# A change to a kernel

A Trainium2 kernel in raw Bass for eight cores. Each change is traced through the code before it is run; then its result is given, and at the end why.

## The kernel

This version passes the check below.

~~~python
import numpy as np
import concourse.bass as bass
import concourse.mybir as mybir
from concourse.bass_utils import run_bass_kernel_spmd
F32 = mybir.dt.float32
BF16 = mybir.dt.bfloat16
AF = mybir.ActivationFunctionType
ALU = mybir.AluOpType
AX = mybir.AxisListType
D = 1024
T = 4096
NCH = 8
HEADS = 8
KEXP = 8
KR = 512
TILE = 512
NT = T // TILE
EPS_LN = 1e-5
EPS_RMS = 1e-6
def _pack_cm(m):
    r, c = m.shape
    return np.ascontiguousarray(
        m.reshape(r // 128, 128, c).transpose(1, 0, 2).reshape(128, -1))
def _tiles(xb):
    return np.ascontiguousarray(
        xb.reshape(NT, TILE, NCH, 128).transpose(0, 3, 2, 1).reshape(NT * 128, NCH * TILE))
def _host_prep(inp):
    g = {k: np.asarray(v, dtype=np.float32) for k, v in inp.items()}
    w = {}
    xs = [_tiles(g["L0_attn_x"][b]) for b in range(8)]
    w["wqkvT"] = _pack_cm(np.ascontiguousarray(g["L0_attn_w_qkv"].T))
    w["woutT"] = _pack_cm(np.ascontiguousarray(g["L0_attn_w_out"].T))
    w["WQ"] = _pack_cm(g["L0_ffn_W_Q"])
    w["WK"] = _pack_cm(g["L0_ffn_W_K"])
    w["WIN"] = _pack_cm(g["L0_ffn_W_inv"])
    w["WINT"] = _pack_cm(np.ascontiguousarray(g["L0_ffn_W_inv"].T))
    w["R1T"] = _pack_cm(np.ascontiguousarray(g["L0_ffn_router_w1"].T))
    w["WOT"] = _pack_cm(np.ascontiguousarray(g["L0_ffn_W_O"].T))
    for name, key in (("Vf", "V_fwd"), ("Wf", "W_fwd"), ("Vix", "W_inv_exp"), ("Wiy", "V_inv")):
        w[name] = _pack_cm(g["L0_ffn_" + key].transpose(1, 0, 2).reshape(D, KR))
    u = np.concatenate([g["L0_ffn_U_fwd"].transpose(1, 0, 2).reshape(D, KR),
                        g["L0_ffn_U_inv"].transpose(1, 0, 2).reshape(D, KR)], axis=1)
    w["U"] = _pack_cm(u)
    w["bT"] = _pack_cm(np.concatenate([g["L0_ffn_b_fwd"].T, g["L0_ffn_b_inv"].T], axis=1))
    r2t = _pack_cm(np.ascontiguousarray(g["L0_ffn_router_w2"].T)).reshape(128, NCH, KEXP)
    r2 = np.zeros((128, 2, NCH, 128), dtype=np.float32)
    r2[:, 0, :, 0:8] = r2t
    r2[:, 1, :, 8:16] = r2t
    w["R2"] = r2.reshape(128, -1)
    w["gamma"] = np.ascontiguousarray(g["L0_attn_norm_weight"].reshape(NCH, 128).T)
    w["r1b"] = np.ascontiguousarray(g["L0_ffn_router_b1"].reshape(NCH, 128).T)
    w["temp"] = np.ascontiguousarray(np.repeat(g["L0_attn_temperature"].reshape(8), 16).reshape(128, 1))
    w["r2b"] = np.ascontiguousarray(np.tile(g["L0_ffn_router_b2"].reshape(8), 2).reshape(16, 1))
    w["eb"] = np.ascontiguousarray(np.tile(g["L0_ffn_expert_bias"].reshape(8), 2).reshape(16, 1))
    alpha = g["L0_ffn_alpha_bi"].reshape(1)
    w["alpha"] = np.ascontiguousarray(np.repeat(alpha, 128).reshape(128, 1))
    w["alpha16"] = np.concatenate([np.ones(8, np.float32), np.repeat(alpha, 8)]).reshape(16, 1)
    w["ident"] = np.eye(128, dtype=np.float32)
    mask = np.full((128, 128), -30000.0, dtype=np.float32)
    for h in range(HEADS):
        mask[16 * h:16 * h + 16, 16 * h:16 * h + 16] = 0.0
    w["mask"] = mask
    nv = np.zeros((128, NT, 4, 2), dtype=np.float32)
    for blk in range(32):
        nv[:, blk // 4, blk % 4, :] = (1.0 / (blk * 128 + np.arange(128) + 1.0))[:, None]
    w["nvinv"] = nv.reshape(128, -1)
    esel = np.zeros((128, NCH, 128), dtype=np.float32)
    for kc in range(NCH):
        for p in range(128):
            esel[2 * kc + p // 64, kc, p] = 1.0
    w["Esel"] = esel.reshape(128, -1)
    return xs, w
FOLD = {"UO": 0, "hF": 16, "vF": 32, "M": 40, "hI": 56, "vI": 72, "C": 80, "BF": 88, "BI": 96, "end": 104}
def rch(ap_, c, w=TILE):
    return ap_[:, c * w:(c + 1) * w]
def vslot(s, what, k):
    first = 8 if s + 1 < NT else 0
    base = 40 * s
    if what == "proj":
        return base + k
    if what == "out":
        return base + first + 24 + k
    pair = first + (2 * k if k < 4 else 8 + 4 * (k - 4))
    if what == "yw":
        return base + pair
    if what == "xv":
        return base + pair + 1
    return base + first + 8 + 4 * (k // 2) + 2 + k % 2
def build_program():
    nc = bass.Bass("TRN2", target_bir_lowering=False)
    dx = nc.dram_tensor("xT", [NT * 128, NCH * TILE], F32, kind="ExternalInput").ap()
    dout = nc.dram_tensor("outT", [NT * 128, NCH * TILE], F32, kind="ExternalOutput").ap()
    dw = {}
    for name, shape in [
        ("wqkvT", [128, NCH * 384]), ("woutT", [128, 1024]),
        ("WQ", [128, NCH * D]), ("WK", [128, NCH * D]), ("WIN", [128, NCH * D]),
        ("WINT", [128, NCH * D]), ("R1T", [128, NCH * D]), ("WOT", [128, NCH * D]),
        ("U", [128, NCH * D]), ("bT", [128, NCH * 16]), ("R2", [128, 2 * NCH * 128]),
        ("Vf", [128, NCH * KR]), ("Wf", [128, NCH * KR]),
        ("Vix", [128, NCH * KR]), ("Wiy", [128, NCH * KR]),
        ("gamma", [128, 8]), ("r1b", [128, 8]), ("temp", [128, 1]),
        ("r2b", [16, 1]), ("eb", [16, 1]), ("alpha", [128, 1]), ("alpha16", [16, 1]),
        ("ident", [128, 128]), ("mask", [128, 128]), ("nvinv", [128, NT * 8]),
        ("Esel", [128, NCH * 128]),
    ]:
        dw[name] = nc.dram_tensor(name, shape, F32, kind="ExternalInput").ap()
    def sb(name, shape, dtype):
        return nc.alloc_sbuf_tensor(name, shape, dtype).ap()
    AhF = sb("AhF", [128, NCH * D], BF16)
    AhI = sb("AhI", [128, NCH * D], BF16)
    AvF = sb("AvF", [128, NCH * KR], BF16)
    AvI = sb("AvI", [128, NCH * KR], BF16)
    R1Tb = nc.alloc_sbuf_tensor("R1Tb", [128, NCH * D], BF16)
    Bfi = R1Tb.ap()
    R1Tb = R1Tb.ap()
    BF, BI = Bfi[:, 0:NCH * KR], Bfi[:, NCH * KR:2 * NCH * KR]
    UO = sb("UO", [128, NCH * D], BF16)
    vfm = sb("vfm", [128, T], BF16)
    WATb = sb("WATb", [128, D], BF16)
    R2b = sb("R2b", [128, 2 * NCH * 128], BF16)
    Eselb = sb("Eselb", [128, NCH * 128], BF16)
    bO = sb("bO", [128, D], BF16)
    wfm = sb("wfm", [128, TILE], BF16)
    m2b = sb("m2b", [128, TILE], F32)
    varb = sb("varb", [128, TILE], F32)
    ssb = [sb("ssb0", [128, TILE], F32), sb("ssb1", [128, TILE], F32)]
    bTb = sb("bTb", [128, NCH * 16], BF16)
    identb = sb("identb", [128, 128], BF16)
    identf = sb("identf", [128, 128], F32)
    nvinvS = sb("nvinvS", [128, NT * 8], F32)
    negid = sb("negid", [128, 128], BF16)
    invd = sb("invd", [128, 128], BF16)
    ones1F = sb("ones1F", [1, 128], F32)
    rkrow = sb("rkrow", [1, 128], F32)
    onesCol = sb("onesCol", [128, 1], F32)
    epsA = sb("epsA", [128, 1], F32)
    epsB = sb("epsB", [128, 1], F32)
    gammaS = sb("gammaS", [128, 8], F32)
    r1bS = sb("r1bS", [128, 8], F32)
    tempS = sb("tempS", [128, 1], F32)
    ethS = sb("ethS", [128, 1], F32)
    r2bS = sb("r2bS", [16, 1], F32)
    ebS = sb("ebS", [16, 1], F32)
    bias2 = sb("bias2", [16, 1], F32)
    alphaS = sb("alphaS", [128, 1], F32)
    alpha16 = sb("alpha16S", [16, 1], F32)
    nqk = sb("nqk", [128, 2 * NT], F32)
    sqn = sb("sqn", [128, 2], F32)
    rqk = sb("rqk", [128, 2], F32)
    sclq = sb("sclq", [128, 1], F32)
    smx1 = sb("smx1", [128, 1], F32)
    smx2 = sb("smx2", [128, 1], F32)
    carry = sb("carry", [128, NCH], F32)
    smxM = sb("smxM", [128, 8], F32)
    sumM = sb("sumM", [128, 8], F32)
    smxQ = sb("smxQ", [128, 8], F32)
    wts = sb("wts", [128, 64], BF16)
    SBUF_TOP = 229344
    base = (nc._sbuf_addr_for_side("left") + 31) // 32 * 32
    KB = 1024
    def at(name, shape, dtype, off):
        size = int(np.prod(shape[1:])) * mybir.dt.size(dtype)
        assert base + off + size <= SBUF_TOP, (name, base + off + size - SBUF_TOP)
        return nc.alloc_sbuf_tensor_at(name, shape, dtype, offset=base + off).ap()
    Ub = at("Ub", [128, NCH * D], BF16, 0)
    WINTb = at("WINTb", [128, NCH * D], BF16, 0)
    WINb = at("WINb", [128, NCH * D], BF16, 0)
    WOTb = at("WOTb", [128, NCH * D], BF16, 16 * KB)
    Vfb = at("Vfb", [128, NCH * KR], BF16, 16 * KB)
    Wiyb = at("Wiyb", [128, NCH * KR], BF16, 16 * KB)
    Vixb = at("Vixb", [128, NCH * KR], BF16, 24 * KB)
    Wfb = at("Wfb", [128, NCH * KR], BF16, 24 * KB)
    WQb = at("WQb", [128, NCH * D], BF16, 32 * KB)
    WKb = at("WKb", [128, NCH * D], BF16, 32 * KB)
    Mb = at("Mb", [128, NCH * D], BF16, 48 * KB)
    Cb = at("Cb", [128, NCH * KR], BF16, 48 * KB)
    x16 = [at(f"x16_{i}", [128, NCH * TILE], BF16, (48 + 8 * i) * KB) for i in range(4)]
    xsq = at("xsq", [128, NCH * TILE], BF16, 80 * KB)
    wqc = at("wqc", [128, NCH * 384], BF16, 88 * KB)
    wqf = at("wqf", [128, NCH * 384], F32, 36 * KB)
    qk = [at(f"qk{i}", [128, 2 * TILE], BF16, (32 + 2 * i) * KB) for i in range(2)]
    trs = [at(f"trs{i}", [128, 1024], BF16, (36 + 2 * i) * KB) for i in range(2)]
    nsqj = at("nsqj", [128, TILE], BF16, 40 * KB)
    woutb = at("woutb", [128, D], BF16, 48 * KB)
    maskS = at("maskS", [128, 128], F32, 50 * KB)
    simsb = at("simsb", [128, 128], F32, 51 * KB)
    colsb = at("colsb", [128, 128], F32, 52 * KB)
    Ab = at("Ab", [128, 128], BF16, 53 * KB)
    ybuf = [at("ybuf0", [128, NCH * TILE], F32, 64 * KB),
            at("ybuf1", [128, NCH * TILE], F32, 0),
            at("ybuf2", [128, NCH * TILE], F32, 16 * KB)]
    cumS = at("cumS", [128, NCH * TILE], F32, 32 * KB)
    P2 = at("P2", [128, NCH * TILE], BF16, 48 * KB)
    yn = [at("yn0", [128, NCH * TILE], BF16, 88 * KB), at("yn1", [128, NCH * TILE], BF16, 56 * KB)]
    ysq0 = at("ysq0", [128, NCH * TILE], BF16, 80 * KB)
    hsb = [at(f"hsb{i}", [128, TILE], BF16, (80 + i) * KB) for i in range(3)]
    lgsb = at("lgsb", [16, TILE], BF16, 83 * KB)
    bank = [nc.alloc_psum_tensor(f"pb{i}", [128, 512], F32).ap() for i in range(8)]
    bank16 = [x.bitcast(BF16) for x in bank]
    names = (
        "ld_wqkv", "ld_gamma", "ld_temp", "ld_mask", "ld_identf", "ld_r1b", "ld_r2b", "ld_eb",
        "ld_alpha", "ld_alpha16", "ld_nvinv", "ld_identb", "ld_wout", "ld_R2", "ld_Esel", "ld_bT",
        "ld_U", "ld_WOT", "ld_WQ", "ld_R1T", "ld_WINT", "ld_Vf", "ld_Vix", "ld_WIN", "ld_Wiy",
        "ld_WK", "ld_Wf", "x_in0", "x_in1", "x_in2", "x_in3", "y_in0", "y_in1", "y_in2", "out_st",
        "consts", "wq_g", "wq_mean", "wq_c", "a_negm", "a_msq", "a_sq", "a_m2", "a_var", "a_ln", "a_s",
        "a_qkv", "a_ev", "a_tr", "a_trs", "a_gram", "a_nsq",
        "eth", "n_sum", "n_sqrt", "n_max", "n_rec", "n_scl", "t_rk", "rk_row", "t_col", "colsb",
        "s_scale", "s_mask", "s_max", "s_exp", "s_sum", "s_rec", "s_A", "t_wat", "wat",
        "t_bO", "bO", "bias2", "fold_mm", "fold_a", "fold_v", "proj0", "res0",
        "cast", "sq", "negm", "msq", "m2", "var", "ln", "rstd", "cen", "norm",
        "h_mm", "gelu", "lg_mm", "lg_ev", "lt", "smax", "ssub", "sexp", "ssum", "srec", "snv", "wts",
        "wt", "wfm", "v_mm", "v_ev", "carry",
    )
    S = {n: nc.alloc_semaphore(n) for n in names}
    def tensor_program(e):
        def column_sums(t_bank, lhs, src, done):
            for c in range(NCH):
                i = e.matmul(bank[t_bank], lhs, rch(src, c), start=(c == 0), stop=(c == NCH - 1))
            i.then_inc(done, 1)
        def a_stats(t):
            b0 = 2 * (t % 2)
            e.wait_ge(S[f"x_in{t % 4}"], 16 * (t // 4 + 1))
            if t >= 2:
                e.wait_ge(S["a_var"], t - 1)
            column_sums(b0, negid, x16[t % 4], S["a_negm"])
            e.wait_ge(S["a_sq"], t + 1)
            column_sums(b0 + 1, invd, xsq, S["a_msq"])
        def a_qkv(t):
            for oc in range(3):
                g = 3 * t + oc
                if g >= 2:
                    e.wait_ge(S["a_ev"], g - 1)
                for c in range(NCH):
                    i = e.matmul(bank[4 + g % 2], wqc[:, c * 384 + oc * 128:c * 384 + (oc + 1) * 128],
                                 rch(x16[t % 4], c), start=(c == 0), stop=(c == NCH - 1))
                i.then_inc(S["a_qkv"], 1)
        def a_transpose(t):
            e.wait_ge(S["a_ev"], 3 * t + 2)
            if t >= 1:
                e.wait_ge(S["a_trs"], t)
            for k in range(4):
                e.transpose(bank16[6][:, k * 256:k * 256 + 128],
                            qk[t % 2][:, k * 128:(k + 1) * 128], identb)
                i = e.transpose(bank16[6][:, k * 256 + 128:k * 256 + 256],
                                qk[t % 2][:, TILE + k * 128:TILE + (k + 1) * 128], identb)
            i.then_inc(S["a_tr"], 1)
        def a_gram(t):
            e.wait_ge(S["a_trs"], t + 1)
            for k in range(4):
                i = e.matmul(bank[7][:, 0:128], trs[t % 2][:, k * 256:k * 256 + 128],
                             trs[t % 2][:, k * 256 + 128:k * 256 + 256],
                             start=(t == 0 and k == 0), stop=(t == NT - 1 and k == 3))
            i.then_inc(S["a_gram"], 1)
        e.wait_ge(S["consts"], 1)
        a_stats(0)
        e.wait_ge(S["wq_g"], NCH)
        for c in range(NCH):
            i = e.matmul(bank[4][:, 0:384], invd, wqc[:, c * 384:(c + 1) * 384], start=(c == 0),
                         stop=(c == NCH - 1))
        i.then_inc(S["wq_mean"], 1)
        a_stats(1)
        e.wait_ge(S["wq_c"], NCH)
        e.wait_ge(S["ld_identb"], 16)
        for t in range(NT):
            a_qkv(t)
            if t >= 1:
                a_gram(t - 1)
            if t + 2 < NT:
                a_stats(t + 2)
            a_transpose(t)
        a_gram(NT - 1)
        def fold_group(g, lhs, lw, lo, rhs, rw, ro):
            if g >= 4:
                e.wait_ge(S["fold_a" if g % 2 == 0 else "fold_v"], (g - 4) // 2 + 1)
            for c in range(NCH):
                i = e.matmul(bank[g % 4], lhs[:, c * lw + lo:c * lw + lo + 128],
                             rhs[:, c * rw + ro:c * rw + ro + 512], start=(c == 0),
                             stop=(c == NCH - 1))
            i.then_inc(S["fold_mm"], 1)
        def fold_wide(name, k0, k1, lhs, rhs):
            for k in range(k0, k1):
                fold_group(FOLD[name] + k, lhs, D, (k // 2) * 128, rhs, D, (k % 2) * 512)
        def fold_narrow(name, lhs, rhs):
            for k in range(NCH):
                fold_group(FOLD[name] + k, lhs, D, k * 128, rhs, KR, 0)
        e.wait_ge(S["a_var"], NT)
        e.wait_ge(S["ld_U"], 16)
        e.wait_ge(S["ld_WOT"], 16)
        fold_wide("UO", 0, 6, Ub, WOTb)
        e.wait_ge(S["n_rec"], 1)
        e.wait_ge(S["ld_identf"], 16)
        e.wait_ge(S["a_ev"], 3 * NT)
        e.transpose(bank[4][0:1, 0:128], rqk[:, 1:2], identf).then_inc(S["t_rk"], 1)
        fold_wide("UO", 6, 10, Ub, WOTb)
        e.wait_ge(S["rk_row"], 1)
        e.matmul(bank[5][:, 0:128], ones1F, rkrow, start=True, stop=True).then_inc(S["t_col"], 1)
        fold_wide("UO", 10, 16, Ub, WOTb)
        e.wait_ge(S["ld_bT"], 16)
        e.wait_ge(S["colsb"], 1)
        for half in range(2):
            for c in range(NCH):
                i = e.matmul(bank[4 + half][0:16, :], bTb[:, c * 16:(c + 1) * 16],
                             WOTb[:, c * D + half * 512:c * D + (half + 1) * 512], start=(c == 0),
                             stop=(c == NCH - 1))
            i.then_inc(S["t_bO"], 1)
        e.wait_ge(S["ld_WQ"], 16)
        e.wait_ge(S["ld_R1T"], 16)
        fold_wide("hF", 0, 2, WQb, R1Tb)
        e.wait_ge(S["s_A"], 1)
        e.wait_ge(S["ld_wout"], 16)
        for half in range(2):
            e.matmul(bank[6 + half], Ab, woutb[:, half * 512:(half + 1) * 512], start=True,
                     stop=True).then_inc(S["t_wat"], 1)
        fold_wide("hF", 2, 6, WQb, R1Tb)
        e.wait_ge(S["wat"], 2)
        e.wait_ge(S["bO"], 2)
        for oc in range(NCH):
            if oc >= 2:
                e.wait_ge(S["res0"], oc - 1)
            e.matmul(bank[4 + oc % 2], WATb[:, oc * 128:(oc + 1) * 128], vfm[:, 0:TILE], start=True,
                     stop=True).then_inc(S["proj0"], 1)
            fold_wide("hF", 6 + oc, 7 + oc, WQb, R1Tb)
        fold_wide("hF", 14, 16, WQb, R1Tb)
        e.wait_ge(S["ld_Vf"], 16)
        fold_narrow("vF", WQb, Vfb)
        e.wait_ge(S["ld_WINT"], 16)
        fold_wide("M", 0, 8, WINTb, WQb)
        e.wait_ge(S["cast"], NCH)
        column_sums(6, negid, yn[0], S["negm"])
        e.wait_ge(S["sq"], NCH)
        column_sums(7, invd, ysq0, S["msq"])
        fold_wide("M", 8, 16, WINTb, WQb)
        e.wait_ge(S["fold_a"], FOLD["hI"] // 2)
        e.wait_ge(S["fold_v"], FOLD["hI"] // 2)
        fold_wide("hI", 0, 16, Mb, R1Tb)
        e.wait_ge(S["ld_Vix"], 16)
        fold_narrow("vI", Mb, Vixb)
        e.wait_ge(S["ld_WIN"], 16)
        e.wait_ge(S["ld_Wiy"], 16)
        fold_narrow("C", WINb, Wiyb)
        e.wait_ge(S["ld_WK"], 16)
        e.wait_ge(S["ld_Wf"], 16)
        fold_narrow("BF", WKb, Wfb)
        e.wait_ge(S["fold_a"], FOLD["BF"] // 2)
        e.wait_ge(S["fold_v"], FOLD["BF"] // 2)
        fold_narrow("BI", WKb, Cb)
        def v_bank(g):
            if g >= 3:
                e.wait_ge(S["v_ev"], g - 2)
            return 3 + g % 3
        def h_group(s, br, jc):
            n = 16 * s + (8 if br else 0) + jc
            if n >= 2:
                e.wait_ge(S["gelu"], n - 1)
            w = AhI if br else AhF
            for c in range(NCH):
                i = e.matmul(bank[n % 2], w[:, c * D + jc * 128:c * D + (jc + 1) * 128],
                             rch(yn[s % 2], c), start=(c == 0), stop=(c == NCH - 1))
            i.then_inc(S["h_mm"], 1)
        def logits(s, k):
            n = 16 * s + k
            e.wait_ge(S["gelu"], n + 1)
            if k == 0 and s >= 1:
                e.wait_ge(S["wfm"], s)
            e.matmul(bank[2], rch(R2b, k, 128), hsb[n % 3], start=(k == 0),
                     stop=(k == 15)).then_inc(S["lg_mm"], 1)
        def proj(s, oc):
            k = v_bank(vslot(s - 1, "proj", oc))
            e.matmul(bank[k], WATb[:, oc * 128:(oc + 1) * 128], vfm[:, s * TILE:(s + 1) * TILE],
                     start=True, stop=True).then_inc(S["v_mm"], 1)
        def stats(s):
            e.wait_ge(S["cast"], NCH * (s + 1))
            e.wait_ge(S["norm"], NCH * s)
            column_sums(6, negid, yn[s % 2], S["negm"])
            e.wait_ge(S["sq"], NCH * (s + 1))
            column_sums(7, invd, P2, S["msq"])
        def branch_mm(s, what, kc):
            k = v_bank(vslot(s, what, kc))
            wide = (BF, BI) if what == "yw" else (AvF, AvI)
            w = wide[kc // 4]
            for c in range(NCH):
                i = e.matmul(bank[k], w[:, c * KR + (kc % 4) * 128:c * KR + (kc % 4 + 1) * 128],
                             rch(yn[s % 2], c), start=(c == 0), stop=(c == NCH - 1))
            i.then_inc(S["v_mm"], 1)
        def spread(s, kc):
            k = v_bank(vslot(s, "wr", kc))
            e.matmul(bank[k], rch(Eselb, kc, 128), wfm, start=True, stop=True).then_inc(S["v_mm"], 1)
        def out_group(s, dc):
            k = v_bank(vslot(s, "out", dc))
            e.matmul(bank[k], bO[:, dc * 128:(dc + 1) * 128], wfm, start=True, stop=False)
            for kc in range(NCH):
                if dc == 0:
                    e.wait_ge(S["v_ev"], vslot(s, "wr", kc) + 1)
                i = e.matmul(bank[k], UO[:, kc * D + dc * 128:kc * D + (dc + 1) * 128], rch(P2, kc),
                             start=False, stop=(kc == NCH - 1))
            i.then_inc(S["v_mm"], 1)
        e.wait_ge(S["ld_R2"], 16)
        e.wait_ge(S["ld_Esel"], 16)
        e.wait_ge(S["fold_a"], FOLD["end"] // 2)
        e.wait_ge(S["fold_v"], FOLD["end"] // 2)
        for s in range(NT):
            e.wait_ge(S["norm"], NCH * (s + 1))
            for jc in range(NCH):
                h_group(s, 0, jc)
                if jc >= 1:
                    logits(s, jc - 1)
                if s + 1 < NT:
                    proj(s + 1, jc)
            for jc in range(NCH):
                h_group(s, 1, jc)
                logits(s, 7 + jc)
            if s + 1 < NT:
                stats(s + 1)
            logits(s, 15)
            for kc in range(NCH):
                branch_mm(s, "yw", kc)
                branch_mm(s, "xv", kc)
                if kc == 0:
                    e.wait_ge(S["lg_ev"], s + 1)
                    for k in range(4):
                        i = e.transpose(bank16[2][:, k * 16:(k + 1) * 16],
                                        lgsb[:, k * 128:(k + 1) * 128], identb[0:16, 0:16])
                    i.then_inc(S["lt"], 1)
                if kc == 3:
                    e.wait_ge(S["wts"], s + 1)
                    for k in range(4):
                        i = e.transpose(bank16[2][0:16, k * 128:(k + 1) * 128],
                                        wts[:, k * 16:(k + 1) * 16], identb)
                    i.then_inc(S["wt"], 1)
                if kc == 4:
                    e.wait_ge(S["wfm"], s + 1)
                if kc >= 4:
                    spread(s, 2 * (kc - 4))
                    spread(s, 2 * (kc - 4) + 1)
            for dc in range(NCH):
                out_group(s, dc)
    def vector_program(e):
        for ap_, val in ((negid, -1.0 / 1024.0), (invd, 1.0 / 1024.0), (ones1F, 1.0), (onesCol, 1.0),
                         (epsA, EPS_LN * EPS_RMS), (epsB, EPS_LN), (wfm, 0.0), (bO, 0.0)):
            i = e.memset(ap_, val)
        i.then_inc(S["consts"], 1)
        e.wait_ge(S["ld_wqkv"], 16)
        e.wait_ge(S["ld_gamma"], 16)
        for c in range(NCH):
            e.tensor_scalar_mul(rch(wqc, c, 384), rch(wqf, c, 384),
                                gammaS[:, c:c + 1]).then_inc(S["wq_g"], 1)
        e.wait_ge(S["wq_mean"], 1)
        for c in range(NCH):
            e.scalar_tensor_tensor(rch(wqc, c, 384), rch(wqf, c, 384), gammaS[:, c:c + 1],
                                   bank[4][:, 0:384], ALU.mult,
                                   ALU.subtract).then_inc(S["wq_c"], 1)
        def a_var(t):
            e.wait_ge(S["a_msq"], t + 1)
            e.wait_ge(S["a_m2"], t + 1)
            if t >= 1:
                e.wait_ge(S["a_ln"], t)
            e.tensor_sub(varb, bank[2 * (t % 2) + 1], m2b).then_inc(S["a_var"], 1)
        def a_qkv(t):
            e.wait_ge(S["a_s"], t + 1)
            for oc in range(3):
                g = 3 * t + oc
                e.wait_ge(S["a_qkv"], g + 1)
                if oc < 2 and t >= 2:
                    e.wait_ge(S["a_tr"], t - 1)
                    e.wait_ge(S["a_nsq"], 2 * (t - 2) + oc + 1)
                dst = vfm[:, t * TILE:(t + 1) * TILE] if oc == 2 else rch(qk[t % 2], oc)
                e.tensor_mul(dst, bank[4 + g % 2], ssb[t % 2]).then_inc(S["a_ev"], 1)
        def a_trs(t):
            e.wait_ge(S["a_tr"], t + 1)
            if t >= 2:
                e.wait_ge(S["a_gram"], t - 1)
            e.tensor_copy(trs[t % 2], bank16[6]).then_inc(S["a_trs"], 1)
        a_var(0)
        for t in range(NT):
            if t + 1 < NT:
                a_var(t + 1)
            a_qkv(t)
            a_trs(t)
        def fold_ev(g):
            e.wait_ge(S["fold_mm"], g + 1)
            if FOLD["UO"] + 8 <= g < FOLD["hF"]:
                e.wait_ge(S["ld_alpha"], 16)
                e.tensor_scalar_mul(fold_dst(g), bank[g % 4], alphaS).then_inc(S["fold_v"], 1)
            else:
                e.tensor_copy(fold_dst(g), bank[g % 4]).then_inc(S["fold_v"], 1)
        e.wait_ge(S["a_nsq"], 2 * NT)
        e.reduce_sum(sqn, nqk.rearrange("p (s t) -> p s t", s=2), AX.X).then_inc(S["n_sum"], 1)
        e.wait_ge(S["n_sqrt"], 1)
        e.tensor_scalar_max(rqk, rqk, 1e-12).then_inc(S["n_max"], 1)
        e.wait_ge(S["n_max"], 1)
        e.reciprocal(rqk, rqk).then_inc(S["n_rec"], 1)
        e.wait_ge(S["n_rec"], 1)
        e.wait_ge(S["eth"], 1)
        e.tensor_mul(sclq, rqk[:, 0:1], ethS).then_inc(S["n_scl"], 1)
        for g in (1, 3, 5, 7, 9):
            fold_ev(g)
        e.wait_ge(S["colsb"], 1)
        e.wait_ge(S["n_scl"], 1)
        e.wait_ge(S["a_gram"], NT)
        e.scalar_tensor_tensor(simsb, bank[7][:, 0:128], sclq, colsb, ALU.mult,
                               ALU.mult).then_inc(S["s_scale"], 1)
        e.wait_ge(S["s_scale"], 1)
        e.wait_ge(S["ld_mask"], 16)
        e.tensor_add(simsb, simsb, maskS).then_inc(S["s_mask"], 1)
        e.wait_ge(S["s_mask"], 1)
        e.reduce_max(smx1, simsb, AX.X, negate=True).then_inc(S["s_max"], 1)
        fold_ev(11)
        e.wait_ge(S["s_exp"], 1)
        e.reduce_sum(smx2, simsb, AX.X).then_inc(S["s_sum"], 1)
        e.wait_ge(S["s_sum"], 1)
        e.reciprocal(smx2, smx2).then_inc(S["s_rec"], 1)
        e.wait_ge(S["s_rec"], 1)
        e.tensor_scalar_mul(Ab, simsb, smx2).then_inc(S["s_A"], 1)
        for g in (13, 15, 17):
            fold_ev(g)
        for half in range(2):
            e.wait_ge(S["t_wat"], half + 1)
            e.tensor_copy(WATb[:, half * 512:(half + 1) * 512],
                          bank[6 + half]).then_inc(S["wat"], 1)
        e.wait_ge(S["ld_r2b"], 16)
        e.wait_ge(S["ld_eb"], 16)
        e.tensor_add(bias2, r2bS, ebS).then_inc(S["bias2"], 1)
        fold_ev(19)
        fold_ev(21)
        e.wait_ge(S["y_in0"], 16)
        for oc in range(NCH):
            e.wait_ge(S["proj0"], oc + 1)
            e.tensor_add(rch(ybuf[0], oc), rch(ybuf[0], oc), bank[4 + oc % 2]).then_inc(S["res0"], 1)
            if oc % 2 == 1:
                fold_ev(22 + oc)
        for g in range(31, 49, 2):
            fold_ev(g)
        e.wait_ge(S["msq"], 1)
        e.wait_ge(S["m2"], 1)
        e.tensor_sub(varb, bank[7], m2b).then_inc(S["var"], 1)
        def centre(s, c):
            e.tensor_add(rch(yn[s % 2], c), rch(ybuf[s % 3], c), bank[6]).then_inc(S["cen"], 1)
        def normalise(s, c):
            e.wait_ge(S["cen"], NCH * s + c + 1)
            e.tensor_mul(rch(yn[s % 2], c), rch(yn[s % 2], c), ssb[0]).then_inc(S["norm"], 1)
        for c in range(NCH):
            fold_ev(49 + 2 * c)
            centre(0, c)
        e.wait_ge(S["rstd"], 1)
        for c in range(NCH):
            fold_ev(65 + 2 * c)
            normalise(0, c)
        for g in range(81, FOLD["end"], 2):
            fold_ev(g)
        def residual(s, oc):
            g = vslot(s - 1, "proj", oc)
            e.wait_ge(S["v_mm"], g + 1)
            y = rch(ybuf[s % 3], oc)
            e.tensor_add(y, y, bank[3 + g % 3]).then_inc(S["v_ev"], 1)
        def scan(s, kc):
            g = vslot(s, "yw", kc)
            n = NCH * s + kc
            e.wait_ge(S["v_mm"], g + 1)
            if s >= 1:
                e.wait_ge(S["carry"], n - 7)
            e.tensor_tensor_scan(rch(cumS, kc), onesCol.broadcast_to([128, TILE]), bank[3 + g % 3],
                                 carry[:, kc:kc + 1] if s > 0 else 0.0, ALU.mult,
                                 ALU.add).then_inc(S["v_ev"], 1)
            e.wait_ge(S["v_ev"], g + 1)
            e.tensor_copy(carry[:, kc:kc + 1],
                          rch(cumS, kc)[:, TILE - 1:TILE]).then_inc(S["carry"], 1)
        def product(s, kc):
            g = vslot(s, "xv", kc)
            e.wait_ge(S["v_mm"], g + 1)
            e.wait_ge(S["carry"], NCH * s + kc + 1)
            e.tensor_mul(rch(cumS, kc), rch(cumS, kc), bank[3 + g % 3]).then_inc(S["v_ev"], 1)
        def weighted(s, kc):
            g = vslot(s, "wr", kc)
            e.wait_ge(S["v_mm"], g + 1)
            e.wait_ge(S["v_ev"], vslot(s, "xv", kc) + 1)
            e.tensor_mul(rch(P2, kc), rch(cumS, kc), bank[3 + g % 3]).then_inc(S["v_ev"], 1)
        w8 = wts.rearrange("p (g e) -> p g e", e=8)
        def softmax_front(s):
            src = bank16[2][:, 0:64].rearrange("p (g e) -> p g e", e=8)
            e.wait_ge(S["lt"], s + 1)
            e.reduce_max(smxM, src, AX.X, negate=True).then_inc(S["smax"], 1)
            e.wait_ge(S["smax"], s + 1)
            e.tensor_add(w8, src, smxM.unsqueeze(2).broadcast_to([128, 8, 8])).then_inc(S["ssub"], 1)
        def softmax_back(s):
            e.wait_ge(S["sexp"], s + 1)
            e.reduce_sum(sumM, w8, AX.X).then_inc(S["ssum"], 1)
            e.wait_ge(S["ssum"], s + 1)
            e.reciprocal(sumM, sumM).then_inc(S["srec"], 1)
            e.wait_ge(S["srec"], s + 1)
            e.tensor_mul(smxQ, nvinvS[:, s * 8:(s + 1) * 8], sumM).then_inc(S["snv"], 1)
            e.wait_ge(S["snv"], s + 1)
            e.tensor_mul(w8, w8, smxQ.unsqueeze(2).broadcast_to([128, 8, 8])).then_inc(S["wts"], 1)
        e.wait_ge(S["ld_nvinv"], 16)
        e.wait_ge(S["bias2"], 1)
        for s in range(NT):
            more = s + 1 < NT
            if more:
                e.wait_ge(S[f"y_in{(s + 1) % 3}"], 16 * ((s + 1) // 3 + 1))
                for oc in range(NCH):
                    residual(s + 1, oc)
            e.wait_ge(S["lg_mm"], 16 * (s + 1))
            e.tensor_scalar_add(lgsb, bank[2][0:16, :], bias2).then_inc(S["lg_ev"], 1)
            for kc in range(NCH):
                scan(s, kc)
                product(s, kc)
                if kc == 0:
                    softmax_front(s)
                    if more:
                        e.wait_ge(S["msq"], s + 2)
                        e.wait_ge(S["m2"], s + 2)
                        e.wait_ge(S["ln"], s + 1)
                        e.tensor_sub(varb, bank[7], m2b).then_inc(S["var"], 1)
                if kc == 1:
                    softmax_back(s)
                if more and kc < 4:
                    centre(s + 1, 2 * kc)
                    centre(s + 1, 2 * kc + 1)
                if kc >= 4:
                    weighted(s, 2 * (kc - 4))
                    weighted(s, 2 * (kc - 4) + 1)
            if more:
                e.wait_ge(S["rstd"], s + 2)
            for dc in range(NCH):
                g = vslot(s, "out", dc)
                e.wait_ge(S["v_mm"], g + 1)
                y = rch(ybuf[s % 3], dc)
                e.tensor_add(y, y, bank[3 + g % 3]).then_inc(S["v_ev"], 1)
                if more and dc < 4:
                    normalise(s + 1, 2 * dc)
                    normalise(s + 1, 2 * dc + 1)
    def fold_dst(g):
        for name, dst, wide in (("BI", BI, False), ("BF", BF, False), ("C", Cb, False),
                                ("vI", AvI, False), ("hI", AhI, True), ("M", Mb, True),
                                ("vF", AvF, False), ("hF", AhF, True), ("UO", UO, True)):
            if g >= FOLD[name]:
                return rch(dst, g - FOLD[name])
    def scalar_program(e):
        def a_sq(t):
            e.wait_ge(S[f"x_in{t % 4}"], 16 * (t // 4 + 1))
            if t >= 1:
                e.wait_ge(S["a_msq"], t)
            e.activation(xsq, x16[t % 4], AF.Square).then_inc(S["a_sq"], 1)
        def a_scale(t):
            e.wait_ge(S["a_negm"], t + 1)
            if t >= 1:
                e.wait_ge(S["a_s"], t)
            e.activation(m2b, bank[2 * (t % 2)], AF.Square).then_inc(S["a_m2"], 1)
            e.wait_ge(S["a_var"], t + 1)
            e.activation(m2b, varb, AF.Ln, bias=epsA, scale=1.0 + EPS_RMS).then_inc(S["a_ln"], 1)
            e.wait_ge(S["a_ln"], t + 1)
            if t >= 2:
                e.wait_ge(S["a_ev"], 3 * (t - 1))
            e.activation(ssb[t % 2], m2b, AF.Exp, scale=-0.5).then_inc(S["a_s"], 1)
        def a_norms(t):
            for side in range(2):
                e.wait_ge(S["a_ev"], 3 * t + side + 1)
                if t + side >= 1:
                    e.wait_ge(S["a_nsq"], 2 * t + side)
                e.activation(nsqj, rch(qk[t % 2], side), AF.Square,
                             accum_out=nqk[:, side * NT + t:side * NT + t + 1]).then_inc(S["a_nsq"], 1)
        e.wait_ge(S["consts"], 1)
        a_sq(0)
        e.wait_ge(S["ld_temp"], 16)
        e.activation(ethS, tempS, AF.Exp).then_inc(S["eth"], 1)
        a_scale(0)
        a_sq(1)
        e.wait_ge(S["wq_c"], NCH)
        for t in range(NT):
            if t + 1 < NT:
                a_scale(t + 1)
            if t + 2 < NT:
                a_sq(t + 2)
            a_norms(t)
        def fold_ev(g):
            e.wait_ge(S["fold_mm"], g + 1)
            if FOLD["UO"] + 8 <= g < FOLD["hF"]:
                e.wait_ge(S["ld_alpha"], 16)
                e.activation(fold_dst(g), bank[g % 4], AF.Copy, scale=alphaS).then_inc(S["fold_a"], 1)
            else:
                e.copy(fold_dst(g), bank[g % 4]).then_inc(S["fold_a"], 1)
        e.wait_ge(S["n_sum"], 1)
        e.activation(rqk, sqn, AF.Sqrt).then_inc(S["n_sqrt"], 1)
        for g in (0, 2, 4):
            fold_ev(g)
        e.wait_ge(S["t_rk"], 1)
        e.copy(rkrow, bank[4][0:1, 0:128]).then_inc(S["rk_row"], 1)
        for g in (6, 8):
            fold_ev(g)
        e.wait_ge(S["t_col"], 1)
        e.copy(colsb, bank[5][:, 0:128]).then_inc(S["colsb"], 1)
        fold_ev(10)
        e.wait_ge(S["s_max"], 1)
        e.activation(simsb, simsb, AF.Exp, bias=smx1).then_inc(S["s_exp"], 1)
        for g in (12, 14):
            fold_ev(g)
        e.wait_ge(S["ld_alpha16"], 16)
        for half in range(2):
            e.wait_ge(S["t_bO"], half + 1)
            e.activation(bO[0:16, half * 512:(half + 1) * 512], bank[4 + half][0:16, :], AF.Copy,
                         scale=alpha16).then_inc(S["bO"], 1)
        for g in range(16, 30, 2):
            fold_ev(g)
        for c in range(NCH):
            fold_ev(30 + 2 * c)
            e.wait_ge(S["res0"], c + 1)
            e.copy(rch(yn[0], c), rch(ybuf[0], c)).then_inc(S["cast"], 1)
            e.activation(rch(ysq0, c), rch(ybuf[0], c), AF.Square).then_inc(S["sq"], 1)
        fold_ev(46)
        def mean_square(s):
            e.wait_ge(S["negm"], s + 1)
            e.activation(m2b, bank[6], AF.Square).then_inc(S["m2"], 1)
        def scale(s):
            e.wait_ge(S["var"], s + 1)
            e.activation(m2b, varb, AF.Ln, bias=epsB).then_inc(S["ln"], 1)
            e.wait_ge(S["ln"], s + 1)
            e.wait_ge(S["norm"], NCH * s)
            e.activation(ssb[0], m2b, AF.Exp, scale=-0.5).then_inc(S["rstd"], 1)
        mean_square(0)
        fold_ev(48)
        scale(0)
        for g in range(50, FOLD["end"], 2):
            fold_ev(g)
        def gelu(s, k):
            n = 16 * s + k
            e.wait_ge(S["h_mm"], n + 1)
            if n >= 3:
                e.wait_ge(S["lg_mm"], n - 2)
            e.activation(hsb[n % 3], bank[n % 2], AF.Gelu,
                         bias=r1bS[:, k % 8:k % 8 + 1]).then_inc(S["gelu"], 1)
        e.wait_ge(S["ld_r1b"], 16)
        for s in range(NT):
            more = s + 1 < NT
            for jc in range(NCH):
                gelu(s, jc)
                if more and jc >= 1:
                    e.wait_ge(S["v_ev"], vslot(s, "proj", jc - 1) + 1)
                    e.copy(rch(yn[(s + 1) % 2], jc - 1), rch(ybuf[(s + 1) % 3], jc - 1)).then_inc(S["cast"], 1)
            for jc in range(NCH):
                gelu(s, 8 + jc)
                if more:
                    if jc == 0:
                        e.wait_ge(S["v_ev"], vslot(s, "proj", 7) + 1)
                        e.copy(rch(yn[(s + 1) % 2], 7), rch(ybuf[(s + 1) % 3], 7)).then_inc(S["cast"], 1)
                        e.wait_ge(S["msq"], s + 1)
                    e.activation(rch(P2, jc), rch(ybuf[(s + 1) % 3], jc),
                                 AF.Square).then_inc(S["sq"], 1)
            if more:
                mean_square(s + 1)
            e.wait_ge(S["ssub"], s + 1)
            e.activation(wts, wts, AF.Exp).then_inc(S["sexp"], 1)
            if more:
                scale(s + 1)
            e.wait_ge(S["wt"], s + 1)
            e.copy(wfm[0:16, :], bank16[2][0:16, 0:TILE]).then_inc(S["wfm"], 1)
    def sync_program(e):
        for dst, name in ((wqf, "wqkvT"), (gammaS, "gamma"), (tempS, "temp"), (identf, "ident"),
                          (alphaS, "alpha"), (alpha16, "alpha16"), (r1bS, "r1b"),
                          (r2bS, "r2b"), (ebS, "eb"), (nvinvS, "nvinv")):
            key = {"wqkvT": "ld_wqkv", "ident": "ld_identf"}.get(name, "ld_" + name)
            e.dma_start(out=dst, in_=dw[name]).then_inc(S[key], 16)
        def load(s):
            e.dma_start(out=ybuf[s % 3], in_=dx[s * 128:(s + 1) * 128, :]).then_inc(S[f"y_in{s % 3}"], 16)
        e.wait_ge(S["a_qkv"], 3 * NT)
        e.wait_ge(S["a_sq"], NT)
        e.dma_start(out=maskS, in_=dw["mask"]).then_inc(S["ld_mask"], 16)
        load(0)
        e.wait_ge(S["fold_mm"], FOLD["BF"])
        load(1)
        e.wait_ge(S["fold_mm"], FOLD["BI"])
        load(2)
        for s in range(NT):
            for q in range(4):
                e.wait_ge(S["v_ev"], vslot(s, "out", 2 * q + 1) + 1)
                e.dma_start(out=dout[s * 128:(s + 1) * 128, q * 1024:(q + 1) * 1024],
                            in_=ybuf[s % 3][:, q * 1024:(q + 1) * 1024]).then_inc(S["out_st"], 16)
            if s + 3 < NT or s == NT - 1:
                e.wait_ge(S["out_st"], 64 * (s + 1))
            if s + 3 < NT:
                load(s + 3)
    def gpsimd_program(e):
        def load(dst, name, key):
            e.dma_start(out=dst, in_=dw[name]).then_inc(S[key], 16)
        def x_load(t):
            if t >= 4:
                e.wait_ge(S["a_qkv"], 3 * (t - 3))
                e.wait_ge(S["a_sq"], t - 3)
            e.dma_start(out=x16[t % 4], in_=dx[t * 128:(t + 1) * 128, :]).then_inc(S[f"x_in{t % 4}"], 16)
        for t in range(4):
            x_load(t)
            if t == 0:
                load(identb, "ident", "ld_identb")
        for t in range(4, NT):
            x_load(t)
        load(Ub, "U", "ld_U")
        load(WOTb, "WOT", "ld_WOT")
        load(bTb, "bT", "ld_bT")
        load(R1Tb, "R1T", "ld_R1T")
        e.wait_ge(S["a_qkv"], 3 * NT)
        e.wait_ge(S["a_sq"], NT)
        load(woutb, "woutT", "ld_wout")
        e.wait_ge(S["a_gram"], NT)
        e.wait_ge(S["a_nsq"], 2 * NT)
        load(WQb, "WQ", "ld_WQ")
        load(R2b, "R2", "ld_R2")
        load(Eselb, "Esel", "ld_Esel")
        e.wait_ge(S["t_bO"], 2)
        load(Vfb, "Vf", "ld_Vf")
        load(WINTb, "WINT", "ld_WINT")
        load(Vixb, "Vix", "ld_Vix")
        e.wait_ge(S["fold_mm"], FOLD["M"])
        load(Wiyb, "Wiy", "ld_Wiy")
        e.wait_ge(S["fold_mm"], FOLD["hI"])
        load(WINb, "WIN", "ld_WIN")
        load(WKb, "WK", "ld_WK")
        e.wait_ge(S["fold_mm"], FOLD["C"])
        load(Wfb, "Wf", "ld_Wf")
    with nc.Block() as block:
        block.tensor(tensor_program)
        block.vector(vector_program)
        block.scalar(scalar_program)
        block.sync(sync_program)
        block.gpsimd(gpsimd_program)
    return nc
def kernel(**inputs):
    xs, w = _host_prep(inputs)
    nc = build_program()
    in_maps = []
    for b in range(8):
        m = {"xT": xs[b]}
        m.update(w)
        in_maps.append(m)
    r = run_bass_kernel_spmd(nc, in_maps, core_ids=list(range(8)))
    outs = []
    for b in range(8):
        o = np.asarray(r.results[b]["outT"], dtype=np.float32)
        outs.append(o.reshape(NT, 128, NCH, TILE).transpose(0, 3, 2, 1).reshape(T, D))
    return np.ascontiguousarray(np.stack(outs, axis=0))
~~~

## The check

Each version is built for the chip and then run in the instruction-level simulator with its race detector on. The run must end, and the outputs must be finite and agree with the reference within bounds. A version can fail by a data race, a semaphore race, a deadlock, NaN or inf, wrong values, a read of memory that it has not written, or a refusal by the build. The simulator fills memory that was never written with NaN and refuses most reads of bytes that still belong to an earlier tile.

## Change 1, to the kernel above

~~~diff
--- before.py
+++ after.py
@@ -33,7 +33,6 @@
     w["WQ"] = _pack_cm(g["L0_ffn_W_Q"])
     w["WK"] = _pack_cm(g["L0_ffn_W_K"])
     w["WIN"] = _pack_cm(g["L0_ffn_W_inv"])
-    w["WINT"] = _pack_cm(np.ascontiguousarray(g["L0_ffn_W_inv"].T))
     w["R1T"] = _pack_cm(np.ascontiguousarray(g["L0_ffn_router_w1"].T))
     w["WOT"] = _pack_cm(np.ascontiguousarray(g["L0_ffn_W_O"].T))
     for name, key in (("Vf", "V_fwd"), ("Wf", "W_fwd"), ("Vix", "W_inv_exp"), ("Wiy", "V_inv")):
@@ -70,7 +69,7 @@
             esel[2 * kc + p // 64, kc, p] = 1.0
     w["Esel"] = esel.reshape(128, -1)
     return xs, w
-FOLD = {"UO": 0, "hF": 16, "vF": 32, "M": 40, "hI": 56, "vI": 72, "C": 80, "BF": 88, "BI": 96, "end": 104}
+FOLD = {"UO": 0, "N": 16, "VX": 32, "C": 40, "vF": 48, "vI": 56, "hF": 64, "hI": 80, "BF": 96, "BI": 104, "end": 112}
 def rch(ap_, c, w=TILE):
     return ap_[:, c * w:(c + 1) * w]
 def vslot(s, what, k):
@@ -94,7 +93,7 @@
     for name, shape in [
         ("wqkvT", [128, NCH * 384]), ("woutT", [128, 1024]),
         ("WQ", [128, NCH * D]), ("WK", [128, NCH * D]), ("WIN", [128, NCH * D]),
-        ("WINT", [128, NCH * D]), ("R1T", [128, NCH * D]), ("WOT", [128, NCH * D]),
+        ("R1T", [128, NCH * D]), ("WOT", [128, NCH * D]),
         ("U", [128, NCH * D]), ("bT", [128, NCH * 16]), ("R2", [128, 2 * NCH * 128]),
         ("Vf", [128, NCH * KR]), ("Wf", [128, NCH * KR]),
         ("Vix", [128, NCH * KR]), ("Wiy", [128, NCH * KR]),
@@ -163,17 +162,17 @@
         assert base + off + size <= SBUF_TOP, (name, base + off + size - SBUF_TOP)
         return nc.alloc_sbuf_tensor_at(name, shape, dtype, offset=base + off).ap()
     Ub = at("Ub", [128, NCH * D], BF16, 0)
-    WINTb = at("WINTb", [128, NCH * D], BF16, 0)
-    WINb = at("WINb", [128, NCH * D], BF16, 0)
+    WQb = at("WQb", [128, NCH * D], BF16, 0)
     WOTb = at("WOTb", [128, NCH * D], BF16, 16 * KB)
-    Vfb = at("Vfb", [128, NCH * KR], BF16, 16 * KB)
-    Wiyb = at("Wiyb", [128, NCH * KR], BF16, 16 * KB)
-    Vixb = at("Vixb", [128, NCH * KR], BF16, 24 * KB)
-    Wfb = at("Wfb", [128, NCH * KR], BF16, 24 * KB)
-    WQb = at("WQb", [128, NCH * D], BF16, 32 * KB)
+    Vixb = at("Vixb", [128, NCH * KR], BF16, 16 * KB)
+    Wiyb = at("Wiyb", [128, NCH * KR], BF16, 24 * KB)
+    Cb = at("Cb", [128, NCH * KR], BF16, 16 * KB)
+    Vfb = at("Vfb", [128, NCH * KR], BF16, 24 * KB)
+    WINb = at("WINb", [128, NCH * D], BF16, 32 * KB)
     WKb = at("WKb", [128, NCH * D], BF16, 32 * KB)
-    Mb = at("Mb", [128, NCH * D], BF16, 48 * KB)
-    Cb = at("Cb", [128, NCH * KR], BF16, 48 * KB)
+    Nb = at("Nb", [128, NCH * D], BF16, 48 * KB)
+    Wfb = at("Wfb", [128, NCH * KR], BF16, 80 * KB)
+    VXb = AhI[:, 0:NCH * KR]
     x16 = [at(f"x16_{i}", [128, NCH * TILE], BF16, (48 + 8 * i) * KB) for i in range(4)]
     xsq = at("xsq", [128, NCH * TILE], BF16, 80 * KB)
     wqc = at("wqc", [128, NCH * 384], BF16, 88 * KB)
@@ -181,11 +180,11 @@
     qk = [at(f"qk{i}", [128, 2 * TILE], BF16, (32 + 2 * i) * KB) for i in range(2)]
     trs = [at(f"trs{i}", [128, 1024], BF16, (36 + 2 * i) * KB) for i in range(2)]
     nsqj = at("nsqj", [128, TILE], BF16, 40 * KB)
-    woutb = at("woutb", [128, D], BF16, 48 * KB)
-    maskS = at("maskS", [128, 128], F32, 50 * KB)
-    simsb = at("simsb", [128, 128], F32, 51 * KB)
-    colsb = at("colsb", [128, 128], F32, 52 * KB)
-    Ab = at("Ab", [128, 128], BF16, 53 * KB)
+    woutb = at("woutb", [128, D], BF16, 80 * KB)
+    maskS = at("maskS", [128, 128], F32, 82 * KB)
+    simsb = at("simsb", [128, 128], F32, 83 * KB)
+    colsb = at("colsb", [128, 128], F32, 84 * KB)
+    Ab = at("Ab", [128, 128], BF16, 85 * KB)
     ybuf = [at("ybuf0", [128, NCH * TILE], F32, 64 * KB),
             at("ybuf1", [128, NCH * TILE], F32, 0),
             at("ybuf2", [128, NCH * TILE], F32, 16 * KB)]
@@ -200,7 +199,7 @@
     names = (
         "ld_wqkv", "ld_gamma", "ld_temp", "ld_mask", "ld_identf", "ld_r1b", "ld_r2b", "ld_eb",
         "ld_alpha", "ld_alpha16", "ld_nvinv", "ld_identb", "ld_wout", "ld_R2", "ld_Esel", "ld_bT",
-        "ld_U", "ld_WOT", "ld_WQ", "ld_R1T", "ld_WINT", "ld_Vf", "ld_Vix", "ld_WIN", "ld_Wiy",
+        "ld_U", "ld_WOT", "ld_WQ", "ld_R1T", "ld_Vf", "ld_Vix", "ld_WIN", "ld_Wiy",
         "ld_WK", "ld_Wf", "x_in0", "x_in1", "x_in2", "x_in3", "y_in0", "y_in1", "y_in2", "out_st",
         "consts", "wq_g", "wq_mean", "wq_c", "a_negm", "a_msq", "a_sq", "a_m2", "a_var", "a_ln", "a_s",
         "a_qkv", "a_ev", "a_tr", "a_trs", "a_gram", "a_nsq",
@@ -303,15 +302,15 @@
                              WOTb[:, c * D + half * 512:c * D + (half + 1) * 512], start=(c == 0),
                              stop=(c == NCH - 1))
             i.then_inc(S["t_bO"], 1)
-        e.wait_ge(S["ld_WQ"], 16)
+        e.wait_ge(S["ld_WIN"], 16)
         e.wait_ge(S["ld_R1T"], 16)
-        fold_wide("hF", 0, 2, WQb, R1Tb)
+        fold_wide("N", 0, 2, WINb, R1Tb)
         e.wait_ge(S["s_A"], 1)
         e.wait_ge(S["ld_wout"], 16)
         for half in range(2):
             e.matmul(bank[6 + half], Ab, woutb[:, half * 512:(half + 1) * 512], start=True,
                      stop=True).then_inc(S["t_wat"], 1)
-        fold_wide("hF", 2, 6, WQb, R1Tb)
+        fold_wide("N", 2, 6, WINb, R1Tb)
         e.wait_ge(S["wat"], 2)
         e.wait_ge(S["bO"], 2)
         for oc in range(NCH):
@@ -319,30 +318,25 @@
                 e.wait_ge(S["res0"], oc - 1)
             e.matmul(bank[4 + oc % 2], WATb[:, oc * 128:(oc + 1) * 128], vfm[:, 0:TILE], start=True,
                      stop=True).then_inc(S["proj0"], 1)
-            fold_wide("hF", 6 + oc, 7 + oc, WQb, R1Tb)
-        fold_wide("hF", 14, 16, WQb, R1Tb)
-        e.wait_ge(S["ld_Vf"], 16)
-        fold_narrow("vF", WQb, Vfb)
-        e.wait_ge(S["ld_WINT"], 16)
-        fold_wide("M", 0, 8, WINTb, WQb)
+            fold_wide("N", 6 + oc, 7 + oc, WINb, R1Tb)
+        fold_wide("N", 14, 16, WINb, R1Tb)
+        e.wait_ge(S["ld_Vix"], 16)
+        fold_narrow("VX", WINb, Vixb)
         e.wait_ge(S["cast"], NCH)
         column_sums(6, negid, yn[0], S["negm"])
         e.wait_ge(S["sq"], NCH)
         column_sums(7, invd, ysq0, S["msq"])
-        fold_wide("M", 8, 16, WINTb, WQb)
-        e.wait_ge(S["fold_a"], FOLD["hI"] // 2)
-        e.wait_ge(S["fold_v"], FOLD["hI"] // 2)
-        fold_wide("hI", 0, 16, Mb, R1Tb)
-        e.wait_ge(S["ld_Vix"], 16)
-        fold_narrow("vI", Mb, Vixb)
-        e.wait_ge(S["ld_WIN"], 16)
         e.wait_ge(S["ld_Wiy"], 16)
         fold_narrow("C", WINb, Wiyb)
+        e.wait_ge(S["ld_WQ"], 16)
+        e.wait_ge(S["ld_Vf"], 16)
+        fold_narrow("vF", WQb, Vfb)
+        fold_narrow("vI", WQb, VXb)
+        fold_wide("hF", 0, 16, WQb, R1Tb)
+        fold_wide("hI", 0, 16, WQb, Nb)
         e.wait_ge(S["ld_WK"], 16)
         e.wait_ge(S["ld_Wf"], 16)
         fold_narrow("BF", WKb, Wfb)
-        e.wait_ge(S["fold_a"], FOLD["BF"] // 2)
-        e.wait_ge(S["fold_v"], FOLD["BF"] // 2)
         fold_narrow("BI", WKb, Cb)
         def v_bank(g):
             if g >= 3:
@@ -478,7 +472,7 @@
             a_trs(t)
         def fold_ev(g):
             e.wait_ge(S["fold_mm"], g + 1)
-            if FOLD["UO"] + 8 <= g < FOLD["hF"]:
+            if FOLD["UO"] + 8 <= g < FOLD["N"]:
                 e.wait_ge(S["ld_alpha"], 16)
                 e.tensor_scalar_mul(fold_dst(g), bank[g % 4], alphaS).then_inc(S["fold_v"], 1)
             else:
@@ -528,7 +522,7 @@
             e.tensor_add(rch(ybuf[0], oc), rch(ybuf[0], oc), bank[4 + oc % 2]).then_inc(S["res0"], 1)
             if oc % 2 == 1:
                 fold_ev(22 + oc)
-        for g in range(31, 49, 2):
+        for g in range(31, 41, 2):
             fold_ev(g)
         e.wait_ge(S["msq"], 1)
         e.wait_ge(S["m2"], 1)
@@ -539,13 +533,13 @@
             e.wait_ge(S["cen"], NCH * s + c + 1)
             e.tensor_mul(rch(yn[s % 2], c), rch(yn[s % 2], c), ssb[0]).then_inc(S["norm"], 1)
         for c in range(NCH):
-            fold_ev(49 + 2 * c)
+            fold_ev(41 + 2 * c)
             centre(0, c)
         e.wait_ge(S["rstd"], 1)
         for c in range(NCH):
-            fold_ev(65 + 2 * c)
+            fold_ev(57 + 2 * c)
             normalise(0, c)
-        for g in range(81, FOLD["end"], 2):
+        for g in range(73, FOLD["end"], 2):
             fold_ev(g)
         def residual(s, oc):
             g = vslot(s - 1, "proj", oc)
@@ -629,9 +623,8 @@
                     normalise(s + 1, 2 * dc)
                     normalise(s + 1, 2 * dc + 1)
     def fold_dst(g):
-        for name, dst, wide in (("BI", BI, False), ("BF", BF, False), ("C", Cb, False),
-                                ("vI", AvI, False), ("hI", AhI, True), ("M", Mb, True),
-                                ("vF", AvF, False), ("hF", AhF, True), ("UO", UO, True)):
+        for name, dst in (("BI", BI), ("BF", BF), ("hI", AhI), ("hF", AhF), ("vI", AvI), ("vF", AvF),
+                          ("C", Cb), ("VX", VXb), ("N", Nb), ("UO", UO)):
             if g >= FOLD[name]:
                 return rch(dst, g - FOLD[name])
     def scalar_program(e):
@@ -673,7 +666,7 @@
             a_norms(t)
         def fold_ev(g):
             e.wait_ge(S["fold_mm"], g + 1)
-            if FOLD["UO"] + 8 <= g < FOLD["hF"]:
+            if FOLD["UO"] + 8 <= g < FOLD["N"]:
                 e.wait_ge(S["ld_alpha"], 16)
                 e.activation(fold_dst(g), bank[g % 4], AF.Copy, scale=alphaS).then_inc(S["fold_a"], 1)
             else:
@@ -698,14 +691,13 @@
             e.wait_ge(S["t_bO"], half + 1)
             e.activation(bO[0:16, half * 512:(half + 1) * 512], bank[4 + half][0:16, :], AF.Copy,
                          scale=alpha16).then_inc(S["bO"], 1)
-        for g in range(16, 30, 2):
+        for g in range(16, 24, 2):
             fold_ev(g)
         for c in range(NCH):
-            fold_ev(30 + 2 * c)
+            fold_ev(24 + 2 * c)
             e.wait_ge(S["res0"], c + 1)
             e.copy(rch(yn[0], c), rch(ybuf[0], c)).then_inc(S["cast"], 1)
             e.activation(rch(ysq0, c), rch(ybuf[0], c), AF.Square).then_inc(S["sq"], 1)
-        fold_ev(46)
         def mean_square(s):
             e.wait_ge(S["negm"], s + 1)
             e.activation(m2b, bank[6], AF.Square).then_inc(S["m2"], 1)
@@ -716,9 +708,9 @@
             e.wait_ge(S["norm"], NCH * s)
             e.activation(ssb[0], m2b, AF.Exp, scale=-0.5).then_inc(S["rstd"], 1)
         mean_square(0)
-        fold_ev(48)
+        fold_ev(40)
         scale(0)
-        for g in range(50, FOLD["end"], 2):
+        for g in range(42, FOLD["end"], 2):
             fold_ev(g)
         def gelu(s, k):
             n = 16 * s + k
@@ -761,12 +753,12 @@
         def load(s):
             e.dma_start(out=ybuf[s % 3], in_=dx[s * 128:(s + 1) * 128, :]).then_inc(S[f"y_in{s % 3}"], 16)
         e.wait_ge(S["a_qkv"], 3 * NT)
-        e.wait_ge(S["a_sq"], NT)
+        e.wait_ge(S["a_msq"], NT)
         e.dma_start(out=maskS, in_=dw["mask"]).then_inc(S["ld_mask"], 16)
         load(0)
         e.wait_ge(S["fold_mm"], FOLD["BF"])
         load(1)
-        e.wait_ge(S["fold_mm"], FOLD["BI"])
+        e.wait_ge(S["fold_mm"], FOLD["end"])
         load(2)
         for s in range(NT):
             for q in range(4):
@@ -795,24 +787,21 @@
         load(WOTb, "WOT", "ld_WOT")
         load(bTb, "bT", "ld_bT")
         load(R1Tb, "R1T", "ld_R1T")
-        e.wait_ge(S["a_qkv"], 3 * NT)
-        e.wait_ge(S["a_sq"], NT)
+        e.wait_ge(S["a_msq"], NT)
         load(woutb, "woutT", "ld_wout")
         e.wait_ge(S["a_gram"], NT)
         e.wait_ge(S["a_nsq"], 2 * NT)
-        load(WQb, "WQ", "ld_WQ")
+        load(WINb, "WIN", "ld_WIN")
         load(R2b, "R2", "ld_R2")
         load(Eselb, "Esel", "ld_Esel")
         e.wait_ge(S["t_bO"], 2)
+        load(Vixb, "Vix", "ld_Vix")
+        load(Wiyb, "Wiy", "ld_Wiy")
+        load(WQb, "WQ", "ld_WQ")
+        e.wait_ge(S["fold_mm"], FOLD["vF"])
         load(Vfb, "Vf", "ld_Vf")
-        load(WINTb, "WINT", "ld_WINT")
-        load(Vixb, "Vix", "ld_Vix")
-        e.wait_ge(S["fold_mm"], FOLD["M"])
-        load(Wiyb, "Wiy", "ld_Wiy")
-        e.wait_ge(S["fold_mm"], FOLD["hI"])
-        load(WINb, "WIN", "ld_WIN")
         load(WKb, "WK", "ld_WK")
-        e.wait_ge(S["fold_mm"], FOLD["C"])
+        e.wait_ge(S["msq"], 1)
         load(Wfb, "Wf", "ld_Wf")
     with nc.Block() as block:
         block.tensor(tensor_program)
~~~

### Trace

1. The diff, in order.
- Host prep and `dw`: `WINT` is dropped.
- `FOLD`: new order UO 0, N 16, VX 32, C 40, vF 48, vI 56, hF 64, hI 80, BF 96, BI 104, end 112.
- SBUF map (KB): WQb 0-16; Vixb and Cb 16-24; Wiyb and Vfb 24-32; WINb and WKb 32-48; Nb 48-64; Wfb 80-88; VXb is the first half of AhI; woutb, maskS, simsb, colsb and Ab move to 80-86.
- `names`: `ld_WINT` goes.
- Tensor: new fold sequence; four `fold_a`/`fold_v` waits removed.
- Vector and scalar: eviction ranges, `fold_dst`, the alpha range.
- Sync: `a_msq` replaces `a_sq`; load(2) waits for `FOLD["end"]`.
- Gpsimd: loads reordered, with new waits on `fold_mm` 48 and `msq` 1.

2. Algebra. A fold computes lhs^T rhs. Before, M = W_inv·WQ and hI = M^T·R1T = WQ^T·W_inv^T·R1T. Now N = WIN^T·R1T and hI = WQ^T·N, the same product. vI was M^T·Vix and is now WQ^T·(WIN^T·Vix), also the same. C, BF and BI keep their formulas. One bf16 intermediate replaces another of similar size, so the rounding is of the same kind.

3. Layouts. N group k covers row block k//2 and half k%2, stored at 512·k, which equals (k//2)·D + (k%2)·512; `fold_wide("hI", 0, 16, WQb, Nb)` reads it with rw = D. VX chunk k sits at 512·k and is read with rw = KR. Both match. `fold_dst` tests names from 104 down to 0, so group 16 gives Nb chunk 0, group 40 Cb chunk 0 and group 111 BI chunk 7. The alpha range is groups 8 to 15, unchanged.

4. Is every group evicted exactly once and in order? Vector: 1 to 21 by the unchanged lines, 23, 25, 27, 29 in the res0 loop, 31 to 39, 41 to 55, 57 to 71, 73 to 111. Scalar: 0 to 14, 16 to 22, 24 to 38, 40, 42 to 110. That is 56 each, and the tensor engine waits for 112//2 = 56 on both.

5. Are the removed waits needed? Group g waits until its bank's group g-4 has been evicted. vI starts at 56. Group 56 waits `fold_a` >= 27, so evens through 52 are out; group 55 waited `fold_v` >= 26, so odds through 51 are out. VX ends at 39, so its copies are covered. hI at 80 reads N (ending at 31), and BI at 104 reads C (ending at 47). The gaps of sixteen groups or more make the bank waits sufficient.

6. Bytes 0-32 KB. WQb replaces Ub, while Vixb and Wiyb replace WOTb. All three loads follow `e.wait_ge(S["t_bO"], 2)`, and the bO matmuls come after all UO matmuls. The Trainium skill's TensorE page states that matmuls start and complete in program order, so the last reads are over.
Cb replaces Vixb: its first write follows `fold_mm` >= 41, after VX ended at 40. Vfb replaces Wiyb after `fold_mm` >= 48, exactly when C finishes reading.
ybuf1 over WQb waits for 96, after hI's group 95. ybuf2 over Cb and Vfb waits for 112, after BI's group 111. An earlier wait at BI would have been too soon for Cb, but the diff moved it.

7. Bytes 32-64 KB. WINb covers qk, trs, nsqj and the old wqf. The `a_gram` and `a_nsq` waits precede its load, and the transposes and trs copies lie behind `a_gram`. WKb replaces WINb after `fold_mm` 48, when its last reader C is done.
Nb covers x16_0 and x16_1. It is now written early, at group 16, but every `a_qkv` and `a_stats` read precedes group 16 on the tensor engine, and `xsq` squares are behind `a_msq`. P2 and yn1 reuse Nb only after main-loop `h_mm` values, so after hI has read it.

8. Bytes 80-88 KB are the densest reuse. woutb and maskS land in xsq: both loads wait `a_msq` >= 8, the completion of the last xsq read. Dropping `a_qkv` before woutb matters only for x16, which woutb no longer overlaps; sync retains it for load(0).
colsb waits `t_col`; simsb's write waits `colsb` and `a_gram`. Their ranges 82, 83, 84 and 85 KB are disjoint.
Could ysq0 overwrite woutb, Ab or simsb too early? The first Square follows `res0` >= 1. That follows proj0, which follows `wat` 2, hence `t_wat` 2 and s_A. Every reader is done.
Wfb then replaces ysq0 after `msq` >= 1, which the tensor engine raises after the last ysq0 column sum. hsb and lgsb follow main-loop matmuls, after BF has read Wfb.

9. VXb in AhI. hI's first eviction follows `fold_mm` >= 81, and vI stopped reading at 64. No earlier AhI use exists. BF and BI overwrite R1Tb from group 96; hF, its last reader, ended at 80.

10. Does anything cycle? Scalar's c = 7 trip needs group 38, issued in VX before the tensor engine's `cast` wait. Group 36 needs group 32's eviction, in trip c = 4, which needs only `res0` 4 beforehand. Group 28 needs group 24, the first act of trip c = 0. Vector evicts through 39 before waiting for `msq`; group 41 needs only odds through 37.
After `msq`, C's group 44 needs group 40's eviction; scalar does mean_square(0) on `negm`, then 40. scale(0) needs `var`, issued by vector before 41. Vector's `rstd` wait follows 55, for which scalar must evict through 50 after scale(0), with no circular wait.
The tensor engine waits `ld_Vf` after raising 48, which is what gpsimd waits for. gpsimd's `msq` wait comes before Wfb only, and `msq` is raised before C. The sequence advances.

11. Banks. Folds stay in 0 to 3, proj0 in 4 and 5, the statistics in 6 and 7; `wat` has drained 6 and 7 before negm and msq. Centre reads bank 6 after waiting `msq` and `m2`, so the scalar read is past.

12. Semaphores. `a_msq` and `msq` each rise on the tensor engine alone. ld_WIN and ld_WQ each get one load of 16. The WINT name survives nowhere in the new code, and the arena top stays at 96 KB.

13. Weighing: no fault was met. The riskiest new access is Wfb over ysq0 and the attention temporaries, closed by `e.wait_ge(S["msq"], 1)`; next is Cb over Vixb, closed by `fold_mm` order. The forecast is a pass, with residual doubt over an unseen ordering rule of the race detector.

Verdict before the run: it passes the check (chance of passing: 91 in 100).

### Result

The version passed the check. It also gave the right result on a Trainium2 chip.

## Why change 1 passed

A near version read memory that it had not written, or went out of bounds:

~~~text
RuntimeError: Attempt to read data for sbuf tensor woutb_66 (id: 76) accessed memory that's potentially conflicting with
  - Nb_52 (line 163, 
~~~

From that version to this one:

~~~diff
--- before.py
+++ after.py
@@ -181,9 +181,9 @@
     trs = [at(f"trs{i}", [128, 1024], BF16, (36 + 2 * i) * KB) for i in range(2)]
     nsqj = at("nsqj", [128, TILE], BF16, 40 * KB)
-    woutb = at("woutb", [128, D], BF16, 48 * KB)
-    maskS = at("maskS", [128, 128], F32, 50 * KB)
-    simsb = at("simsb", [128, 128], F32, 51 * KB)
-    colsb = at("colsb", [128, 128], F32, 52 * KB)
-    Ab = at("Ab", [128, 128], BF16, 53 * KB)
+    woutb = at("woutb", [128, D], BF16, 80 * KB)
+    maskS = at("maskS", [128, 128], F32, 82 * KB)
+    simsb = at("simsb", [128, 128], F32, 83 * KB)
+    colsb = at("colsb", [128, 128], F32, 84 * KB)
+    Ab = at("Ab", [128, 128], BF16, 85 * KB)
     ybuf = [at("ybuf0", [128, NCH * TILE], F32, 64 * KB),
             at("ybuf1", [128, NCH * TILE], F32, 0),
@@ -754,5 +754,5 @@
             e.dma_start(out=ybuf[s % 3], in_=dx[s * 128:(s + 1) * 128, :]).then_inc(S[f"y_in{s % 3}"], 16)
         e.wait_ge(S["a_qkv"], 3 * NT)
-        e.wait_ge(S["a_sq"], NT)
+        e.wait_ge(S["a_msq"], NT)
         e.dma_start(out=maskS, in_=dw["mask"]).then_inc(S["ld_mask"], 16)
         load(0)
@@ -788,6 +788,5 @@
         load(bTb, "bT", "ld_bT")
         load(R1Tb, "R1T", "ld_R1T")
-        e.wait_ge(S["a_qkv"], 3 * NT)
-        e.wait_ge(S["a_sq"], NT)
+        e.wait_ge(S["a_msq"], NT)
         load(woutb, "woutT", "ld_wout")
         e.wait_ge(S["a_gram"], NT)
~~~

The riskiest place is `woutb`. The new `Nb` fills 48 to 64 KB. `fold_wide("N", 0, 2, WINb, R1Tb)` is issued before the `t_wat` matmuls that read `woutb`, and scalar's eviction of group 16 waits only for `fold_mm`, never for `t_wat`.

In the near version `woutb` sat at 48 KB, so groups 16 and 17 (1 KB each) went to its two KB. The message names the pair: a read of `woutb_66` conflicting with `Nb_52`. Only groups 16 and 17 write those bytes of `Nb`, and neither eviction waits for `t_wat`. In the kernel before the change the 48 KB buffer was `Mb`, first written by group 40, issued after `t_wat`, while hF went to `AhF`.

The passing version puts `woutb` at 80 KB, and `maskS`, `simsb`, `colsb` and `Ab` at 82 to 86 KB. That space is `xsq`, last read by the `a_msq` column sums. Hence `e.wait_ge(S["a_msq"], NT)` stands before both the `woutb` and `maskS` loads; the old `a_sq` wait would show only that `xsq` was written.

Later, `ysq0` there follows `res0`, hence `wat` and `t_wat`; `Wfb` follows `msq`. The deciding rule is from the code and message: aliased bytes must not be rewritten before their last read.

The trace in hindsight. Step 8 decided it: the two loads into `xsq` wait for `a_msq` >= 8, and the first Square follows `res0`, `wat` and `t_wat`. Step 7 saw that `Nb` is written early, from group 16, but did not say that this would hit `woutb` at 48 KB; step 13 ranked `Wfb` over `ysq0` as the riskiest access instead. Recounted, the 56 evictions per engine, the bank waits, and the load thresholds 48, 96 and 112 hold. The result settles the doubt over the race detector for this version, and the chip run gave the right result.

To carry over. When a reordering makes a result buffer written earlier, list every temporary sharing its bytes and check that its last read precedes the first new write; if the temporary moves, make its load wait for the last reader of its new place, not only for that place's writer.
